# Reordering of the per-tile attention step on TensorE, VectorE and GpSimd: output projection, query features, gating, second-norm statistics and residual

A Trainium2 kernel in raw Bass, reviewed for correctness before it was run.

## The reference

~~~python
import numpy as np
import jax
import jax.numpy as jnp
def _softmax(x, axis=-1):
    return jax.nn.softmax(x, axis=axis)
def _gelu(x):
    return jax.nn.gelu(x, approximate=True)
def _silu(x):
    return jax.nn.silu(x)
def _sigmoid(x):
    return jax.nn.sigmoid(x)
def _layernorm(x, axis=-1, eps=1e-05):
    m = jnp.mean(x, axis=axis, keepdims=True)
    v = jnp.var(x, axis=axis, keepdims=True)
    return (x - m) / jnp.sqrt(v + eps)
def _scatter_add(tgt, idx, src, axis=0):
    return tgt.at[idx].add(src)
def _segment_sum(src, seg, n):
    return jax.ops.segment_sum(src, seg, n)
kernel_name = 'mk_adaln_d1_jaxref_r8_b7d60c'
def setup_inputs(seed: int=0):
    np.random.seed(seed)
    _w = jnp.asarray
    def _L0_attn_setup():
        import jax, jax.numpy as jnp
        import numpy as np
        B, T, HID = (1, 256, 256)
        H = 16
        D = HID // H
        EPS = 1e-05
        def _layer_norm(x, eps=1e-05):
            mu = jnp.mean(x, axis=-1, keepdims=True)
            var = jnp.mean((x - mu) ** 2, axis=-1, keepdims=True)
            return (x - mu) * jax.lax.rsqrt(var + eps)
        def _feature_map(x, gamma, beta):
            return _layer_norm(x * gamma + beta)
        key = jax.random.key(seed)
        ks = jax.random.split(key, 8)
        s = HID ** (-0.5)
        return {'hidden_states': jax.random.normal(ks[0], (B, T, HID), jnp.float32), 'Wq': jax.random.normal(ks[1], (HID, HID), jnp.float32) * s, 'Wk': jax.random.normal(ks[2], (HID, HID), jnp.float32) * s, 'Wv': jax.random.normal(ks[3], (HID, HID), jnp.float32) * s, 'Wo': jax.random.normal(ks[4], (HID, HID), jnp.float32) * s, 'gamma': 1.0 + 0.1 * jax.random.normal(ks[5], (D,), jnp.float32), 'beta': 0.1 * jax.random.normal(ks[6], (D,), jnp.float32)}
    _L0_attn_in = _L0_attn_setup()
    def _L0_ffn_setup():
        import jax, jax.numpy as jnp
        import numpy as np
        DIM_IN = 256
        DIM_HIDDEN = 1024
        key = jax.random.key(seed)
        k_x, k_g, k_u, k_d = jax.random.split(key, 4)
        s_in = 1.0 / np.sqrt(DIM_IN)
        s_hid = 1.0 / np.sqrt(DIM_HIDDEN)
        x = jax.random.normal(k_x, (4, 256, DIM_IN), dtype=jnp.float32)
        w_gate = jax.random.uniform(k_g, (DIM_HIDDEN, DIM_IN), jnp.float32, -s_in, s_in)
        w_up = jax.random.uniform(k_u, (DIM_HIDDEN, DIM_IN), jnp.float32, -s_in, s_in)
        w_down = jax.random.uniform(k_d, (DIM_IN, DIM_HIDDEN), jnp.float32, -s_hid, s_hid)
        return {'x': x, 'w_gate': w_gate, 'w_up': w_up, 'w_down': w_down}
    _L0_ffn_in = _L0_ffn_setup()
    _L0_c = _w((lambda *s: np.random.randn(*s).astype(np.float32) * 0.05)(4, 256))
    _L0_wmod = _w((lambda *s: np.random.randn(*s).astype(np.float32) * 0.05)(256, 6 * 256) * 256 ** (-0.5))
    _d = {'L0_attn_hidden_states': _L0_attn_in['hidden_states'], 'L0_attn_Wq': _L0_attn_in['Wq'], 'L0_attn_Wk': _L0_attn_in['Wk'], 'L0_attn_Wv': _L0_attn_in['Wv'], 'L0_attn_Wo': _L0_attn_in['Wo'], 'L0_attn_gamma': _L0_attn_in['gamma'], 'L0_attn_beta': _L0_attn_in['beta'], 'L0_ffn_w_gate': _L0_ffn_in['w_gate'], 'L0_ffn_w_up': _L0_ffn_in['w_up'], 'L0_ffn_w_down': _L0_ffn_in['w_down'], 'L0_c': _L0_c, 'L0_wmod': _L0_wmod}
    _x0 = _d['L0_attn_hidden_states']
    _d['L0_attn_hidden_states'] = jax.random.normal(jax.random.fold_in(jax.random.key(seed), 1), (4, 1024, 256), dtype=_x0.dtype)
    del _x0
    return _d
def reference(L0_attn_hidden_states, L0_attn_Wq, L0_attn_Wk, L0_attn_Wv, L0_attn_Wo, L0_attn_gamma, L0_attn_beta, L0_ffn_w_gate, L0_ffn_w_up, L0_ffn_w_down, L0_c, L0_wmod):
    def _L0_attn_ref(hidden_states, Wq, Wk, Wv, Wo, gamma, beta):
        import jax, jax.numpy as jnp
        import numpy as np
        B, T, HID = (1, 256, 256)
        H = 16
        D = HID // H
        EPS = 1e-05
        def _layer_norm(x, eps=1e-05):
            mu = jnp.mean(x, axis=-1, keepdims=True)
            var = jnp.mean((x - mu) ** 2, axis=-1, keepdims=True)
            return (x - mu) * jax.lax.rsqrt(var + eps)
        def _feature_map(x, gamma, beta):
            return _layer_norm(x * gamma + beta)
        b, t, _ = hidden_states.shape
        q = (hidden_states @ Wq.T).reshape(b, t, H, D)
        k = (hidden_states @ Wk.T).reshape(b, t, H, D)
        v = (hidden_states @ Wv.T).reshape(b, t, H, D)
        q = _feature_map(q, gamma, beta)
        k = _feature_map(k, gamma, beta)
        q = q * D ** (-0.5)
        attn = jnp.einsum('bqhd,bkhd->bhqk', q, k) ** 2
        mask = jnp.tril(jnp.ones((t, t), dtype=bool))
        attn = jnp.where(mask, attn, 0.0)
        o = jnp.einsum('bhqk,bkhd->bqhd', attn, v)
        z = jnp.sum(attn, axis=-1)
        o = o / (jnp.swapaxes(z, 1, 2)[..., None] + EPS)
        o = o.reshape(b, t, H * D)
        return o @ Wo.T
    def _L0_ffn_ref(x, w_gate, w_up, w_down):
        import jax, jax.numpy as jnp
        import numpy as np
        DIM_IN = 256
        DIM_HIDDEN = 1024
        gate = jnp.einsum('bsd,hd->bsh', x, w_gate)
        up = jnp.einsum('bsd,hd->bsh', x, w_up)
        gated = jax.nn.silu(gate) * up
        return jnp.einsum('bsh,dh->bsd', gated, w_down)
    x = L0_attn_hidden_states
    mod = (_silu(L0_c) @ L0_wmod).reshape(L0_c.shape[0], 6, 1, -1)
    sa, ca, ga, sb, cb, gb = (mod[:, 0], mod[:, 1], mod[:, 2], mod[:, 3], mod[:, 4], mod[:, 5])
    ga = (2 * (ga >= 0) - 1) * jnp.maximum(jnp.abs(ga), 0.25)
    gb = (2 * (gb >= 0) - 1) * jnp.maximum(jnp.abs(gb), 0.25)
    h = _layernorm(x, axis=-1) * (1 + ca) + sa
    x = x + ga * _L0_attn_ref(h, L0_attn_Wq, L0_attn_Wk, L0_attn_Wv, L0_attn_Wo, L0_attn_gamma, L0_attn_beta)
    h = _layernorm(x, axis=-1) * (1 + cb) + sb
    x = x + gb * _L0_ffn_ref(h, L0_ffn_w_gate, L0_ffn_w_up, L0_ffn_w_down)
    return x
_drawn_inputs = setup_inputs
def setup_inputs(seed=0):
    import zlib
    import numpy as np
    out = dict(_drawn_inputs(seed))
    spreads = {}
    factors = {}
    for name, (base, spread) in spreads.items():
        noise = np.random.default_rng([zlib.crc32(name.encode()), seed]).standard_normal(out[name].shape)
        drawn = base * np.exp(spread * noise) if base else spread * noise
        out[name] = jnp.asarray(drawn.astype(out[name].dtype))
    for name, factor in factors.items():
        out[name] = (out[name] * factor).astype(out[name].dtype)
    return out
~~~

## The kernel before

This version passed the check below.

Parts that the change does not touch are left out, as marked.

~~~python
import numpy as np
import concourse.bass as bass
from concourse import mybir
from concourse.alu_op_type import AluOpType as ALU
P = 128
BATCH, SEQ, HID = 4, 1024, 256
HEADS, D = 16, 16
FFN = 1024
LN_EPS = 1e-5
ATT_EPS = 1e-5
KT = HID // P
TILES = BATCH * SEQ // P
TPB = SEQ // P
R = D - 1
NF = R * (R + 1) // 2
PARTS = 3
DV = D + 1
PAIRS = HEADS // 2
HALF = HEADS // 2
MT = FFN // P
ST = 4
SUPERS = TILES // ST
# ... lines 23 to 51 left out
def wait(eng, sem, count):
    if isinstance(count, int) and count <= 0:
        return
    eng.wait_ge(sem, count)
def build(nc, x, w_q, w_k, w_v_t, w_o_t, gamma, beta, w_gate_t, w_up_t, w_down_t, c_t, w_mod, const32, const16, out):
# ... lines 57 to 59 left out
    ACT = mybir.ActivationFunctionType
    AX = mybir.AxisListType
    ctx = ExitStack()
    with ctx:
        def sb(name, shape, dt=F32):
            return ctx.enter_context(nc.sbuf_tensor(name, [P] + shape, dt))
        def ps(name, shape, dt=F32):
            return ctx.enter_context(nc.psum_tensor(name, [P] + shape, dt))
        def sem(name):
            return ctx.enter_context(nc.semaphore(name))
# ... lines 70 to 149 left out
        def _(sp):
# ... lines 151 to 157 left out
            for b in range(BATCH):
                sp.dma_start(xs[:, TPB * b:TPB * (b + 1), :],
                             x[SEQ * b:SEQ * (b + 1), :].rearrange("(t p) d -> p t d", p=P)).then_inc(ld_x if b else ld_x0, 16)
                if b == 0:
                    for i, w in enumerate((w_q, w_k, w_v_t, w_o_t)):
                        sp.dma_start(w_in[:, i, :, :], w.rearrange("(k p) n -> p k n", p=P)).then_inc(
                            ld_qk if i < 2 else ld_vo, 16)
                    sp.dma_start(wmod[:, :, 2 * HID:], mod[:, :, 2 * HID:]).then_inc(ld_mod2, 16)
            sp.wait_ge(pr["mods"], 2)
# ... lines 167 to 175 left out
        def split_product(out_ap, a_hi, a_lo, b_hi, b_lo, ktiles, first=True, last=True):
            mm = None
            for k in range(ktiles):
                for i, (a, b) in enumerate(((a_hi, b_hi), (a_lo, b_hi), (a_hi, b_lo))):
# ... lines 180 to 183 left out
        def _(pe):
# ... lines 185 to 206 left out
            def gate_rows():
# ... lines 208 to 210 left out
                for j, param in enumerate((2, 5)):
                    for b in range(BATCH):
                        dst = (big[1][:, b * HID:(b + 1) * HID] if j == 0 else
                               acc[:, b // 2, (b % 2) * HID:(b % 2 + 1) * HID])
                        for i in range(KT):
# ... lines 216 to 238 left out
            def o_transpose(n):
# ... lines 240 to 243 left out
                mm.then_inc(s["oTp"], 1)
            def o_project(n):
                pe.wait_ge(s["oT_hi"], n + 1)
                pe.wait_ge(s["oT_lo"], n + 1)
# ... lines 248 to 255 left out
                for h in range(HALF):
                    a, c = i * HALF + slot(h), i * HALF + h
                    mm = by_parts(acc_h[:, c, :], at_hi[:, a, :], at_lo[:, a, :], lambda p: vp[:, b, c, p, :], False, True)
                mm.then_inc(s[f"intra{i}"], 1)
            def before(n, b, i):
                wait(pe, s["o_n"], n)
                pe.wait_ge(s["ms3"], n + 1)
                pe.wait_ge(s[f"fqh{i}"], n + 1)
                pe.wait_ge(s[f"fql{i}"], n + 1)
                for h in range(HALF):
                    a, c = i * HALF + slot(h), i * HALF + h
                    mm = by_parts(acc_h[:, c, :], fq_hi[:, a, :], fq_lo[:, a, :], lambda p: ms[:, b, p, c, :],
                                  c == 0, False)
                mm.then_inc(s[f"accp{i}"], 1)
            def state_part(n, b):
                pe.wait_ge(s["v3"], n + 1)
                pe.wait_ge(s["msr"], n + 1)
                for i in range(2):
                    pe.wait_ge(s[f"fkh{i}"], n + 1)
                    pe.wait_ge(s[f"fkl{i}"], n + 1)
                    for h in range(i * HALF, (i + 1) * HALF):
                        mm = by_parts(c2_h[:, h, :], fk_hi[:, h, :], fk_lo[:, h, :], lambda p: vp[:, b, h, p, :], True, True)
                mm.then_inc(s["sdp"], 1)
            def key_features(n, i):
                wait(pe, s[f"fqh{i}"], n)
                for j in range(PAIRS // 2):
                    mm = nc.tensor.matmul(big[i][:, j * 2 * P:(j + 1) * 2 * P], kT[:, i * PAIRS // 2 + j, :], uk,
                                          start=True, stop=True)
                mm.then_inc(s[f"fk{i}p"], 1)
            def scores(n, i):
                pe.wait_ge(s[f"fkh{i}"], n + 1)
                for h in range(HALF):
                    j, e = i * PAIRS // 2 + h // 2, 64 * (h % 2)
                    mm = nc.tensor.matmul(big[i][:, slot(h) * P:(slot(h) + 1) * P], kT[e:e + 64, j, :],
                                          qT[e:e + 64, j, :], start=True, stop=True)
                mm.then_inc(s[f"sc{i}p"], 1)
            def query_features(n, i):
                pe.wait_ge(s[f"at{i}"], n + 1)
                for e in range(2):
                    mm = nc.tensor.matmul(big[i][:, e * 512:(e + 1) * 512], uq[64 * e:64 * e + 64, :],
                                          qT[64 * e:64 * e + 64, i * PAIRS // 2:(i + 1) * PAIRS // 2, :],
                                          start=True, stop=True)
                mm.then_inc(s[f"fq{i}p"], 1)
            def step(n, b, front, back, back2):
                wait(pe, s["yg"], n - 2)
                for c, x16, part, done in ((c0, q16, "q_lo", "qTp"), (c1, k16, "k_lo", "kTp")):
                    pe.wait_ge(s[part], n + 1)
                    for j in range(PAIRS):
                        mm = nc.tensor.transpose(c[:, :].bitcast(F16)[:, j * P:(j + 1) * P],
                                                 x16[:, :, :, :].rearrange("p h r d -> p (h r d)")[:, j * P:(j + 1) * P],
                                                 ident16)
                    mm.then_inc(s[done], 1)
                pe.wait_ge(s["state"], n + 1)
                if back2:
                    o_transpose(n - 2)
                if front:
                    pe.wait_ge(s["qT"], n + 1)
                    x_transpose(n + 1)
                if isinstance(n, int) and n == 0:
                    pe.wait_ge(pr["g1"], 1)
                    pe.wait_ge(pr["modt"], 4)
                pe.wait_ge(s["kT"], n + 1)
                key_features(n, 0)
                key_features(n, 1)
                if front:
                    project_qk(n + 1, 1 - b)
                project_v(n, b)
                pe.wait_ge(s["qT"], n + 1)
                scores(n, 0)
                if back:
                    before(n - 1, 1 - b, 0)
                scores(n, 1)
                if back2:
                    o_project(n - 2)
                pe.wait_ge(s["vr1"], n + 1)
                nc.tensor.matmul(c2[:, 0:HEADS * DV], mix, state[:, :, :].rearrange("p h d -> p (h d)"),
                                 start=True, stop=True).then_inc(s["msp"], 1)
                if back:
                    before(n - 1, 1 - b, 1)
                query_features(n, 0)
                if not front:
                    h2_transpose(0)
                if back:
                    inside(n - 1, 1 - b, 0)
                query_features(n, 1)
                if back:
                    inside(n - 1, 1 - b, 1)
                if front:
                    state_part(n, b)
            wg = [w[:, 0, :].rearrange("p (k n) -> p k n", k=KT) for w in (wf_hi, wf_lo)]
            wu = [w[:, 1, :].rearrange("p (k n) -> p k n", k=KT) for w in (wf_hi, wf_lo)]
            wd = [w[:, 2, :].rearrange("p (m n) -> p m n", m=MT) for w in (wf_hi, wf_lo)]
            def h2_transpose(t):
                pe.wait_ge(fb["xn2"], t + 1)
                first = isinstance(t, int) and t == 0
                for k, c in enumerate((c0, c0 if first else c1)):
                    if first and k == 1:
                        pe.wait_ge(fb["h2"], 1)
                    for i in range(ST):
                        mm = nc.tensor.transpose(c[:, i * P:(i + 1) * P], xn2[:, i, k * P:(k + 1) * P], ident)
                    mm.then_inc(fb["hTp"], 1)
            def gate_up(t, m, buf):
                b = big[m % 2]
                if isinstance(t, int) and t == 0:
                    wait(pe, fb["g"], m - 1)
                else:
                    pe.wait_ge(fb["g"], t * MT + m - 1)
                cols = slice(m * P, (m + 1) * P)
                for w, o, done in ((wg, 0, "gate"), (wu, 512, "up")):
                    split_product(b[:, o:o + 512], lambda k: w[0][:, k, cols], lambda k: w[1][:, k, cols],
                                  lambda k: h2_hi[buf][:, k, :], lambda k: h2_lo[buf][:, k, :], KT).then_inc(fb[done], 1)
            def down(t, m):
                pe.wait_ge(fb["ghi"], t * MT + m + 1)
                pe.wait_ge(fb["glo"], t * MT + m + 1)
                if m == 0:
                    wait(pe, fb["yb"], t)
                for i in range(ST):
                    tok = slice(i * P, (i + 1) * P)
                    mm = split_product(acc[:, i // 2, (i % 2) * HID:(i % 2 + 1) * HID],
                                       lambda k: g_hi[:, m % 2, tok], lambda k: g_lo[:, m % 2, tok],
                                       lambda k: wd[0][:, m, :], lambda k: wd[1][:, m, :], 1,
                                       first=m == 0 and i % 2 == 0, last=m == MT - 1)
                if m == MT - 1:
                    mm.then_inc(fb["down"], 1)
                return mm
            def super_tile(t, buf, last):
                pe.wait_ge(fb["h2hi"], t + 1)
                pe.wait_ge(fb["h2lo"], t + 1)
                for m in range(MT):
                    gate_up(t, m, buf)
                    if m > 0:
                        down(t, m - 1)
                    else:
                        down(t - 1, MT - 1)
                    if m == 3 and not last:
                        h2_transpose(t + 1)
            x_transpose(0)
            pe.wait_ge(pr["wqkhi"], 1)
            pe.wait_ge(pr["wqklo"], 1)
            pe.wait_ge(pr["rows"], 3)
            pe.wait_ge(pr["sel"], 1)
            project_qk(0, 0)
            pe.wait_ge(pr["modt"], 2)
            pe.wait_ge(ld_mod2, 16)
            modulations(((2, 4), (3, 3)))
            gate_rows()
            pe.wait_ge(pr["wvohi"], 1)
            pe.wait_ge(pr["wvolo"], 1)
            for n in range(4):
                step(n, n % 2, True, n > 0, n > 1)
            with pe.Fori(2, TILES // 2 - 1) as u:
                step(u * 2, 0, True, True, True)
                step(u * 2 + 1, 1, True, True, True)
            step(TILES - 2, 0, True, True, True)
            step(TILES - 1, 1, False, True, True)
            pe.wait_ge(fb["wfh"], 3)
            pe.wait_ge(fb["wfl"], 3)
# ... lines 413 to 416 left out
            gate_up(0, 0, 1)
            o_project(TILES - 2)
            pe.wait_ge(s["fqh1"], TILES)
            gate_up(0, 1, 1)
# ... lines 421 to 426 left out
            pe.wait_ge(s["yg"], TILES - 1)
            o_project(TILES - 1)
            down(0, 0).then_inc(fb["down0"], 1)
            down(0, 1)
# ... lines 431 to 442 left out
        def _(act):
# ... lines 444 to 472 left out
            def key_features(n, i):
# ... lines 474 to 478 left out
                nc.scalar.activation(flat(fk_hi, i, NF), src, ACT.Square).then_inc(s[f"fkh{i}"], 1)
            def query_features(n, i):
                src = big[i][:, :].rearrange("p (h n) -> p h n", h=HALF)
                act.wait_ge(s[f"fq{i}p"], n + 1)
# ... lines 483 to 486 left out
            def weights(n, i):
                act.wait_ge(s[f"sc{i}p"], n + 1)
                if isinstance(n, int) and n == 0:
                    act.wait_ge(pr["gfin"], 1)
                wait(act, s[f"atl{i}"], n)
# ... lines 492 to 497 left out
            def modulate2(t):
                wait(act, fb["h2lo"], t)
                first = isinstance(t, int) and t == 0
                for k, c in enumerate((c0, c0 if first else c1)):
                    act.wait_ge(fb["hTp"], t * 2 + k + 1)
                    nc.scalar.activation(h2[:, k, :], c[:, :], ACT.Identity, scale=modt[:, 2, k, bass.ds(t * ST, 1)],
                                         bias=modt[:, 3, k, bass.ds(t * ST, 1)]).then_inc(fb["h2"], 1)
            def silu(t, m):
                act.wait_ge(fb["gate"], t * MT + m + 1)
                if isinstance(t, int) and t == 0:
                    wait(act, fb["g"], m - 1)
                else:
                    act.wait_ge(fb["g"], t * MT + m - 1)
                nc.scalar.activation(sg[:, m % 2, :], big[m % 2][:, 0:512], ACT.Silu).then_inc(fb["sg"], 1)
            def super_tile(t, last):
                for m in range(MT):
                    silu(t, m)
                    if m == 3 and not last:
                        modulate2(t + 1)
            def step(n, b, front, back, back2):
                act.wait_ge(s["kTp"], n + 1)
                nc.scalar.activation(kT[:, :, :].rearrange("p j n -> p (j n)"), c1[:, :].bitcast(F16),
                                     ACT.Copy).then_inc(s["kT"], 1)
                if back2:
                    o_hi(n - 2)
                if front:
                    modulate(n + 1)
                key_features(n, 0)
                key_features(n, 1)
                if front:
                    head_squares(n + 1)
                act.wait_ge(s["v"], n + 1)
# ... lines 530 to 534 left out
                weights(n, 1)
                if front:
                    head_roots(n + 1)
                if not front:
                    roots(3, 0, TILES - ST)
                    modulate2(0)
                query_features(n, 0)
                query_features(n, 1)
                if not front:
                    o_hi(n - 1)
                weights_hi(n, 0)
# ... lines 546 to 556 left out
            for j in range(2):
                if j == 1:
                    roots(2, TPB, TILES)
                act.wait_ge(pr["gates"], j + 1)
                src = big[1][:, :] if j == 0 else acc[:, :, :].rearrange("p a n -> p (a n)")
                nc.scalar.activation(gtmp[1][:, j * BATCH * HID:(j + 1) * BATCH * HID], src, ACT.Abs).then_inc(pr["gabs"], 1)
            for n in range(4):
# ... lines 564 to 591 left out
        def _(dve):
# ... lines 593 to 606 left out
            dve.wait_ge(ld_small, 80)
            ts(gu, helmert, gam[:, 0:1], None, ALU.mult).then_inc(pr["gu"], 1)
            ts(bet_bc, ident, 0.0, bet[:, 0:1], ALU.mult, ALU.add).then_inc(pr["betbc"], 1)
            dve.wait_ge(pr["bias"], 1)
# ... lines 611 to 627 left out
            def modulation_rows(first, last):
                dve.wait_ge(pr["mods"], last // 2)
                for j in range(first, last):
                    src = big[0][:, j * KT * BATCH:(j + 1) * KT * BATCH].rearrange("p (k b) -> p k b", k=KT)
                    for k in range(KT):
                        a = ts(modt[:, j, k, :].rearrange("p (b t) -> p b t", b=BATCH),
                               src[:, k, :].unsqueeze(2).broadcast_to([P, BATCH, TPB]), 1.0 if j % 2 == 0 else 0.0, None,
                               ALU.add)
                    a.then_inc(pr["modt"], 1)
            def norms(time, first, last):
# ... lines 638 to 640 left out
                dve.wait_ge(nr["m"], time)
                ts(mu, d, 0.5, None, ALU.mult).then_inc(nr["mean"], 1)
                tt(a, v_e, v_o, ALU.add).then_inc(nr["v"], 1)
                dve.wait_ge(nr["mean"], time)
# ... lines 645 to 650 left out
                dve.wait_ge(nr["a"], time)
                ts(a, d, LN_EPS, None, ALU.add).then_inc(nr["ae"], 1)
                dve.wait_ge(nr["s"], time)
                nc.vector.reciprocal(d, b).then_inc(nr["y"], 1)
# ... lines 655 to 673 left out
            def head_sums(n):
# ... lines 675 to 677 left out
                ts(ra[:, :], rt[:, :], 1.0 / D, LN_EPS, ALU.mult, ALU.add).then_inc(s["ra"], 1)
            def head_norms(n, ms_of=None, b=0):
                part = [ms[:, b, i, :, :].rearrange("p h d -> p (h d)") for i in range(PARTS)]
                rest = ms_r[:, :, :].rearrange("p h d -> p (h d)")
                m = ms_of
                if n is not None:
                    dve.wait_ge(s["rs"], n + 1)
                    nc.vector.reciprocal(ry[:, :], rs[:, :]).then_inc(s["ry0"], 1)
                if m is not None:
                    dve.wait_ge(s["msp"], m + 1)
                    wait(dve, s["accp1"], m - 1)
                    ts(part[0], c2[:, 0:HEADS * DV], keep[:, bass.ds(m, 1)], None, ALU.mult).then_inc(s["ms1"], 1)
                if n is not None:
                    dve.wait_ge(s["ry0"], n + 1)
                    nc.vector.scalar_tensor_tensor(rt[:, :], ry[:, :], -0.5, ry[:, :], ALU.mult,
                                                   ALU.mult).then_inc(s["rt0"], 1)
                if m is not None:
                    dve.wait_ge(s["ms1"], m + 1)
                    dve.wait_ge(s["v3"], m + 1)
                    nc.vector.scalar_tensor_tensor(rest, c2[:, 0:HEADS * DV], keep[:, bass.ds(m, 1)], part[0],
                                                   ALU.mult, ALU.subtract).then_inc(s["msr"], 1)
                if n is not None:
                    dve.wait_ge(s["rt0"], n + 1)
                    tt(rt[:, :], rt[:, :], ra[:, :], ALU.mult).then_inc(s["rt1"], 1)
                if m is not None:
                    dve.wait_ge(s["msr"], m + 1)
                    cp(part[1], rest).then_inc(s["ms2"], 1)
                if n is not None:
                    dve.wait_ge(s["rt1"], n + 1)
                    nc.vector.scalar_tensor_tensor(rt[:, :], rt[:, :], 1.5, ry[:, :], ALU.add, ALU.mult).then_inc(s["ry"], 1)
                if m is not None:
                    dve.wait_ge(s["ms2"], m + 1)
                    tt(part[2], rest, part[1], ALU.subtract).then_inc(s["ms3"], 1)
                if n is not None:
                    dve.wait_ge(s["ry"], n + 1)
                    tt(qn[:, :, :], c0[:, :].rearrange("p (h d) -> p h d", d=D),
# ... lines 714 to 731 left out
            def normalize(n):
                dve.wait_ge(s["intra1"], n + 1)
                ts(den[:, :], acc_h[:, :, D], D * ATT_EPS, None, ALU.add).then_inc(s["den"], 1)
                dve.wait_ge(s["den"], n + 1)
                nc.vector.reciprocal(rden[:, :], den[:, :]).then_inc(s["rden"], 1)
                dve.wait_ge(s["rden"], n + 1)
                tt(o_n[:, :, :], acc_h[:, :, 0:D], rden[:, :].unsqueeze(2).broadcast_to([P, HEADS, D]),
                   ALU.mult).then_inc(s["o_n"], 1)
            def o_lo(n):
                dve.wait_ge(s["oT_hi"], n + 1)
                tt(oT_lo[:, :, :].rearrange("p k n -> p (k n)"), c2[:, 0:HID],
                   oT_hi[:, :, :].rearrange("p k n -> p (k n)").bitcast(F32), ALU.subtract).then_inc(s["oT_lo"], 1)
            def gate_y(n):
                dve.wait_ge(s["y"], n + 1)
                wait(dve, s["x1"], n)
                tt(yg[:, :], c1[:, 0:HID], gates[:, 0, bass.ds(n // TPB, 1), :].rearrange("p a d -> p (a d)"),
                   ALU.mult).then_inc(s["yg"], 1)
            def stats2(n):
                dve.wait_ge(s["x1"], n + 1)
                nc.vector.bn_stats(bn[:, bass.ds(n, 1), :].rearrange("p a d -> p (a d)"), row(n)).then_inc(s["bn2"], 1)
            def low(name, n, i, w=P):
                full, hi, lo = {"fk": (fk, fk_hi, fk_lo), "at": (at, at_hi, at_lo), "fq": (fq, fq_hi, fq_lo)}[name]
                hs = slice(i * HALF, (i + 1) * HALF)
                dve.wait_ge(s[f"{name}h{i}"], n + 1)
                tt(lo[:, hs, 0:w], full[:, hs, 0:w], hi[:, hs, 0:w], ALU.subtract).then_inc(s[f"{name}l{i}"], 1)
            def layer_norm2(t):
                wait(dve, fb["hTp"], t * 2)
                for i in range(ST):
                    a = ts(xn2[:, i, :], row(t * ST + i), mean[:, bass.ds(t * ST + i, 1)],
                           rstd[:, bass.ds(t * ST + i, 1)], ALU.subtract, ALU.mult)
                a.then_inc(fb["xn2"], 1)
            def split_h2(t, buf):
                dve.wait_ge(fb["h2"], t * 2 + 2)
                cp(h2_hi[buf], h2[:, :, :]).then_inc(fb["h2hi"], 1)
                dve.wait_ge(fb["h2hi"], t + 1)
                tt(h2_lo[buf], h2[:, :, :], h2_hi[buf].bitcast(F32), ALU.subtract).then_inc(fb["h2lo"], 1)
            def finish(t):
                dve.wait_ge(fb["down"], t + 1)
                wait(dve, fb["ob"], t)
                for i in range(ST):
                    a = tt(yb[:, i, :], acc[:, i // 2, (i % 2) * HID:(i % 2 + 1) * HID],
                           gates[:, 1, bass.ds(t // (TPB // ST), 1), :].rearrange("p a d -> p (a d)"), ALU.mult)
                a.then_inc(fb["yb"], 1)
            def gated(t, m):
                i = m % 2
                dve.wait_ge(fb["sg"], t * MT + m + 1)
                dve.wait_ge(fb["up"], t * MT + m + 1)
                tt(g[:, i, :], big[i][:, 512:1024], sg[:, i, :], ALU.mult).then_inc(fb["g"], 1)
                dve.wait_ge(fb["g"], t * MT + m + 1)
                cp(g_hi[:, i, :], g[:, i, :]).then_inc(fb["ghi"], 1)
                dve.wait_ge(fb["ghi"], t * MT + m + 1)
                tt(g_lo[:, i, :], g[:, i, :], g_hi[:, i, :].bitcast(F32), ALU.subtract).then_inc(fb["glo"], 1)
            def super_tile(t, buf, last):
                for m in range(MT):
                    gated(t, m)
                    if m == 0:
                        finish(t - 1)
                    if m == 1 and not last:
                        layer_norm2(t + 1)
                    if m == 4 and not last:
                        split_h2(t + 1, 1 - buf)
            def step(n, b, front, back, back2):
                dve.wait_ge(s["qTp"], n + 1)
                cp(qT[:, :, :].rearrange("p j n -> p (j n)"), c0[:, :].bitcast(F16)).then_inc(s["qT"], 1)
                if back:
                    low("at", n - 1, 0)
                if back2:
                    o_lo(n - 2)
                if front:
                    split_h(n + 1, 1 - b)
                if back:
                    low("at", n - 1, 1)
                low("fk", n, 0, NF)
                if front:
                    head_sums(n + 1)
                split_v(n, b)
                low("fk", n, 1, NF)
                if back2:
                    gate_y(n - 2)
                head_norms(n + 1 if front else None, n, b)
                if not front:
                    norms(3, 0, TILES - ST)
                    layer_norm2(0)
                    split_h2(0, 1)
                if front and not (isinstance(n, int) and n == TILES - 2):
                    layer_norm(n + 2)
                if back2:
                    stats2(n - 2)
                if back:
                    normalize(n - 1)
                if not front:
                    o_lo(n - 1)
                if front:
                    update_state(n)
            dve.wait_ge(pr["vp"], 1)
            dve.wait_ge(pr["fkpad"], 1)
            dve.wait_ge(pr["keep"], 1)
            dve.wait_ge(ld_x0, 16)
            stats(0, TPB)
            modulation_rows(0, 2)
            dve.wait_ge(pr["bn"], TPB)
            norms(1, 0, TPB)
            layer_norm(0)
            dve.wait_ge(pr["wqkhi"], 1)
            tt(wqk_lo[:, :, :].rearrange("p k n -> p (k n)"), big[1][:, :],
               wqk_hi[:, :, :].rearrange("p k n -> p (k n)").bitcast(F32), ALU.subtract).then_inc(pr["wqklo"], 1)
            split_h(0, 0)
            dve.wait_ge(pr["wvohi"], 1)
            tt(wvo_lo[:, :, :, :], w_in[:, 2:4, :, :], wvo_hi[:, :, :, :].bitcast(F32), ALU.subtract).then_inc(pr["wvolo"], 1)
            head_sums(0)
            head_norms(0)
            layer_norm(1)
            dve.wait_ge(ld_x, 16 * (BATCH - 1))
            stats(TPB, TILES)
            dve.wait_ge(pr["bn"], TILES)
            norms(2, TPB, TILES)
            modulation_rows(2, 4)
            for j in range(2):
                dve.wait_ge(pr["gabs"], j + 1)
                src = big[1][:, :] if j == 0 else acc[:, :, :].rearrange("p a n -> p (a n)")
                cols = slice(j * BATCH * HID, (j + 1) * BATCH * HID)
                a = ts(gtmp[0][:, cols], src, 0.0, 2.0, ALU.is_ge, ALU.mult)
            a.then_inc(pr["g1"], 1)
            b = ts(gtmp[1], gtmp[1], 0.25, None, ALU.max)
            b.then_inc(pr["g2"], 1)
            dve.wait_ge(pr["g1"], 1)
            dve.wait_ge(pr["g2"], 1)
            nc.vector.scalar_tensor_tensor(gates[:, :, :, :].rearrange("p j b n -> p (j b n)"), gtmp[0], -1.0,
                                           gtmp[1], ALU.add, ALU.mult).then_inc(pr["gfin"], 1)
            dve.wait_ge(pr["gfin"], 1)
            for n in range(4):
                step(n, n % 2, True, n > 0, n > 1)
            with dve.Fori(2, TILES // 2 - 1) as u:
                step(u * 2, 0, True, True, True)
                step(u * 2 + 1, 1, True, True, True)
            step(TILES - 2, 0, True, True, True)
            step(TILES - 1, 1, False, True, True)
            low("at", TILES - 1, 0)
            low("at", TILES - 1, 1)
            dve.wait_ge(s["fql1"], TILES)
            gate_y(TILES - 2)
            gated(0, 0)
            stats2(TILES - 2)
            gated(0, 1)
            normalize(TILES - 1)
            o_lo(TILES - 1)
            layer_norm2(1)
            gate_y(TILES - 1)
            dve.wait_ge(fb["down0"], 1)
            gated(0, 2)
            stats2(TILES - 1)
            gated(0, 3)
            gated(0, 4)
            split_h2(1, 0)
            norms(4, TILES - ST, TILES)
            for m in range(5, MT):
                gated(0, m)
            with dve.Fori(0, SUPERS // 2 - 1) as u:
                super_tile(u * 2 + 1, 0, False)
                super_tile(u * 2 + 2, 1, False)
            super_tile(SUPERS - 1, 0, True)
            finish(SUPERS - 1)
        @block.gpsimd
        def _(pool):
            nc.gpsimd.memset(tick[:, :], 0.0).then_inc(pr["tick"], 1)
            pool.wait_ge(pr["tick"], 1)
            def low_parts(n):
                pool.wait_ge(s["q_hi"], n + 1)
                nc.gpsimd.tensor_tensor(q16[:, :, 2:4, :], qn[:, 0:HEADS, :].unsqueeze(2).broadcast_to([P, HEADS, 2, D]),
                                        q16[:, :, 0:2, :], ALU.subtract).then_inc(s["q_lo"], 1)
                pool.wait_ge(s["k_hi"], n + 1)
                nc.gpsimd.tensor_tensor(k16[:, :, 1:4:2, :], qn[:, HEADS:, :].unsqueeze(2).broadcast_to([P, HEADS, 2, D]),
                                        k16[:, :, 0:4:2, :], ALU.subtract).then_inc(s["k_lo"], 1)
            def mask(n):
                for i in range(2):
                    a = at[:, i * HALF:(i + 1) * HALF, :]
                    pool.wait_ge(s[f"at{i}"], n + 1)
                    nc.gpsimd.tensor_tensor(tick[:, 2 + i:3 + i], tick[:, 0:1], tick[:, 1:2], ALU.add).then_inc(pr["tick"], 1)
                    nc.gpsimd.affine_select(out=a, in_=a, pattern=[[0, HALF], [1, P]], compare_op=ALU.is_ge, fill=0.0,
                                            base=0, channel_multiplier=-1).then_inc(s[f"am{i}"], 1)
            def residual(n):
                pool.wait_ge(s["yg"], n + 1)
                x1 = xs[:, bass.ds(n, 1), :].rearrange("p a d -> p (a d)")
                nc.gpsimd.tensor_tensor(x1, x1, yg[:, :], ALU.add).then_inc(s["x1"], 1)
            def third_v(n, b):
                pool.wait_ge(s["v2"], n + 1)
                nc.gpsimd.tensor_tensor(vp[:, b, :, 2, 0:D], v_r1, vp[:, b, :, 1, 0:D], ALU.subtract).then_inc(s["v3"], 1)
            def low_fq(n, i):
                pool.wait_ge(s[f"fqh{i}"], n + 1)
                hs = slice(i * HALF, (i + 1) * HALF)
                nc.gpsimd.tensor_tensor(fq_lo[:, hs, :], fq[:, hs, :], fq_hi[:, hs, :], ALU.subtract).then_inc(s[f"fql{i}"], 1)
            def step(n, b, front, back, back2):
                third_v(n, b)
                mask(n)
                if back2:
                    residual(n - 2)
                if front:
                    low_parts(n + 1)
                low_fq(n, 0)
                low_fq(n, 1)
            low_parts(0)
            for n in range(4):
                step(n, n % 2, True, n > 0, n > 1)
                if n < 3:
                    pool.wait_ge(fb["wfh"], n + 1)
                    nc.gpsimd.tensor_tensor(wf_lo[:, n, :], raw, wf_hi[:, n, :].bitcast(F32),
                                            ALU.subtract).then_inc(fb["wfl"], 1)
            with pool.Fori(2, TILES // 2 - 1) as u:
                step(u * 2, 0, True, True, True)
                step(u * 2 + 1, 1, True, True, True)
            step(TILES - 2, 0, True, True, True)
            step(TILES - 1, 1, False, True, True)
            residual(TILES - 2)
            residual(TILES - 1)
            def finish(t):
                pool.wait_ge(fb["yb"], t + 1)
                wait(pool, fb["stored"], t * 16)
                nc.gpsimd.tensor_tensor(ob[:, :, :], xs[:, bass.ds(t * ST, ST), :], yb[:, :, :], ALU.add).then_inc(fb["ob"], 1)
            finish(0)
            with pool.Fori(1, SUPERS) as t:
                finish(t)
def kernel(L0_attn_hidden_states, L0_attn_Wq, L0_attn_Wk, L0_attn_Wv, L0_attn_Wo, L0_attn_gamma, L0_attn_beta,
           L0_ffn_w_gate, L0_ffn_w_up, L0_ffn_w_down, L0_c, L0_wmod):
    import numpy as _np
    import concourse.bacc as _bacc
    from concourse.bass_utils import run_bass_kernel_spmd as _run
    const32, const16 = shape_constants()
    arrays = {
        "in_x": _np.asarray(L0_attn_hidden_states).reshape(BATCH * SEQ, HID),
        "in_wq": _np.asarray(L0_attn_Wq),
        "in_wk": _np.asarray(L0_attn_Wk),
        "in_wv_t": _np.asarray(L0_attn_Wv).T,
        "in_wo_t": _np.asarray(L0_attn_Wo).T,
        "in_gamma": _np.tile(_np.asarray(L0_attn_gamma), P // D).reshape(P, 1),
        "in_beta": _np.tile(_np.asarray(L0_attn_beta), P // D).reshape(P, 1),
        "in_wg_t": _np.asarray(L0_ffn_w_gate).T,
        "in_wu_t": _np.asarray(L0_ffn_w_up).T,
        "in_wd_t": _np.asarray(L0_ffn_w_down).T,
        "in_c_t": _np.asarray(L0_c).T,
        "in_wmod": _np.asarray(L0_wmod),
        "const32": const32,
        "const16": const16,
    }
    arrays = {k: _np.ascontiguousarray(a) for k, a in arrays.items()}
    nc = _bacc.Bacc("TRN2", target_bir_lowering=False, num_devices=1)
    args = [nc.dram_tensor(k, a.shape, mybir.dt.from_np(a.dtype), kind="ExternalInput").ap() for k, a in arrays.items()]
    out = nc.dram_tensor("out", (BATCH * SEQ, HID), mybir.dt.float32, kind="ExternalOutput").ap()
    build(nc, *args, out)
    r = _run(nc, [arrays], core_ids=[0])
    return r.results[0]["out"].reshape(BATCH, SEQ, HID)
~~~

## The change

The change reorders the software-pipelined step so that the critical chain for the next tile is served first. TensorE issues both query-feature matmuls earlier and moves the output projection of tile n-2 to between the two `inside` groups. VectorE runs `head_norms` before `gate_y`, and takes the second-norm statistics one tile later so that they no longer wait on a fresh residual. GpSimd makes the low parts of q and k before it adds the residual.

~~~diff
--- before.py
+++ after.py
@@ -324,21 +324,21 @@
                 scores(n, 0)
                 if back:
                     before(n - 1, 1 - b, 0)
                 scores(n, 1)
-                if back2:
-                    o_project(n - 2)
+                query_features(n, 0)
                 pe.wait_ge(s["vr1"], n + 1)
                 nc.tensor.matmul(c2[:, 0:HEADS * DV], mix, state[:, :, :].rearrange("p h d -> p (h d)"),
                                  start=True, stop=True).then_inc(s["msp"], 1)
                 if back:
                     before(n - 1, 1 - b, 1)
-                query_features(n, 0)
+                query_features(n, 1)
                 if not front:
                     h2_transpose(0)
                 if back:
                     inside(n - 1, 1 - b, 0)
-                query_features(n, 1)
+                if back2:
+                    o_project(n - 2)
                 if back:
                     inside(n - 1, 1 - b, 1)
                 if front:
                     state_part(n, b)
@@ -800,24 +800,24 @@
                 if front:
                     split_h(n + 1, 1 - b)
                 if back:
                     low("at", n - 1, 1)
+                if not isinstance(n, int) or n > 2:
+                    stats2(n - 3)
                 low("fk", n, 0, NF)
                 if front:
                     head_sums(n + 1)
                 split_v(n, b)
                 low("fk", n, 1, NF)
+                head_norms(n + 1 if front else None, n, b)
                 if back2:
                     gate_y(n - 2)
-                head_norms(n + 1 if front else None, n, b)
                 if not front:
                     norms(3, 0, TILES - ST)
                     layer_norm2(0)
                     split_h2(0, 1)
                 if front and not (isinstance(n, int) and n == TILES - 2):
                     layer_norm(n + 2)
-                if back2:
-                    stats2(n - 2)
                 if back:
                     normalize(n - 1)
                 if not front:
                     o_lo(n - 1)
@@ -869,8 +869,9 @@
             low("at", TILES - 1, 0)
             low("at", TILES - 1, 1)
             dve.wait_ge(s["fql1"], TILES)
             gate_y(TILES - 2)
+            stats2(TILES - 3)
             gated(0, 0)
             stats2(TILES - 2)
             gated(0, 1)
             normalize(TILES - 1)
@@ -922,12 +923,12 @@
                 nc.gpsimd.tensor_tensor(fq_lo[:, hs, :], fq[:, hs, :], fq_hi[:, hs, :], ALU.subtract).then_inc(s[f"fql{i}"], 1)
             def step(n, b, front, back, back2):
                 third_v(n, b)
                 mask(n)
+                if front:
+                    low_parts(n + 1)
                 if back2:
                     residual(n - 2)
-                if front:
-                    low_parts(n + 1)
                 low_fq(n, 0)
                 low_fq(n, 1)
             low_parts(0)
             for n in range(4):
~~~

## The check

The check is the build for the chip, then a run in the instruction-level simulator with its race detector on. The run must end, and the outputs must be finite and agree with the reference within bounds. The ways it can end:

A. it passes
B. a data race: two accesses to the same memory (SBUF, PSUM or DRAM) that nothing orders, a PSUM bank conflict among them
C. a semaphore race: a wait that different increments can meet, or an increment or clear that is not ordered with a wait and can change what the wait sees
D. deadlock or hang: instructions wait on each other for ever, whether the build finds the cycle, the simulator stops, or the run times out
E. NaN or inf turns up in an output or on the way
F. wrong values: finite, but they differ from the reference by more than the check allows
G. a read of memory that was never written or still holds another tile's data, or an access out of bounds
H. the build refuses the kernel: no space, an operand or instruction that the hardware rules do not allow, or a check of the builder such as low-precision accumulation
I. the chip stops the program with an error

## The review, before the run

TILES is 32, so `step` runs for n = 0..31. Only n = 31 has `front` false. In-order completion per engine is assumed, as the kernel already does by attaching an increment only to the last instruction of a group.

**c2.** The old `o_project(n - 2)` waited on `oT_hi` and `oT_lo` before the `mix` matmul overwrote `c2`; that order is gone. The matmul still waits on `vr1` at n+1. The left-out lines presumably raise `vr1` in `split_v(n, b)`, which VectorE runs after `o_lo(n - 2)`. `o_lo` itself waits on `oT_hi`, so both readers of `c2` would be finished. `state_part` still waits on `msr`. Judged safe.

**c1.** `o_project(n - 2)` writes it after `kT` at n+1 has been waited for. The step opens with `wait(pe, s["yg"], n - 2)`, so `gate_y(n - 3)` has read the old contents. Safe.

**oT_hi/oT_lo.** They are rewritten only after `o_transpose(n - 1)` in the next step, which is still behind `o_project(n - 2)` in TensorE order. Safe.

**big[0]/big[1].** `query_features(n, i)` still waits on `at{i}`. ScalarE's visible `weights` waits need only `sc{i}p`, `atl{i}` and, at n = 0, `gfin`. None of these needs the `mix` matmul. Safe.

**stats2 counts.** Steps 3..31 cover tiles 0..28, and the tail adds 29, 30 and 31, giving 32 in all. `norms(3, 0, TILES - ST)` needs tiles 0..27, which are done by step 31. `stats2(n - 3)` waits for `x1` at n-2, from `residual(n - 3)` in GpSimd step n-1. Safe.

**GpSimd.** `low_parts(n + 1)` now precedes `residual(n - 2)`. Its `q_hi`/`k_hi` inputs come from `head_norms(n + 1)`, which VectorE now runs before `gate_y`, so the two orders agree. The `q16` and `k16` transposes precede `project_qk(n + 1)` on TensorE, so the overwrite is ordered. Safe.

**Steady state, n = 2..30.** VectorE `head_norms` needs `msp`. TensorE reaches that matmul after `at0` and `vr1`, neither of which needs `gate_y`. `gate_y(n - 2)` then needs `y` from `o_project(n - 2)`, whose TensorE predecessors need `at1` and the low parts already produced. `normalize(n - 1)` follows on `intra1`. No cycle.

**Last step, n = 31. This place deserves the least trust.** With `front` false, TensorE runs `query_features(31, 1)`, `h2_transpose(0)`, `inside(30, 0, 0)`, `o_project(29)`, `inside(30, 0, 1)`.

- `h2_transpose(0)` begins with `pe.wait_ge(fb["xn2"], t + 1)`, that is `xn2 >= 1`.
- The only producer of `xn2` is `layer_norm2`. Its first call is in VectorE's `if not front:` block, after `norms(3, ...)`.
- Ahead of that block VectorE now runs `head_norms(None, 31, 1)` and then `gate_y(29)`.
- `gate_y(29)` executes `dve.wait_ge(s["y"], n + 1)`, that is `y >= 30`.
- `o_project(0)` to `o_project(28)`, in steps 2 to 30, give 29 increments. The thirtieth is `o_project(29)`, which stands behind `h2_transpose(0)` on TensorE.

TensorE therefore waits for `xn2`, which VectorE produces only after `gate_y(29)`. VectorE waits for `y`, which TensorE produces only after `h2_transpose(0)`. Both queues are in order, and no other engine produces either semaphore in the code shown. The old order avoided this because `o_project(n - 2)` came right after `scores(n, 1)`, well before `h2_transpose(0)`. The other engines then block in turn, with ScalarE's `modulate2(0)` waiting on `hTp`.

Shapes, dtypes, operands and arithmetic are unchanged, so build refusals, NaN and wrong values have little room. An earlier race report is possible only through the left-out lines, and none was found.

Chances: A 2%, B 3%, C 1%, D 92%, E 0.5%, F 0.5%, G 0.5%, H 0.25%, I 0.25%.

Forecast: D.

## The result

The version deadlocked.

~~~text
DeadlockException: Deadlock detected!
simulate(): machine quiescent with 30 timeline(s) still parked — deadlock:
  core 0 I-2581: parked on DeviceAcquire { device: Engine { engine: PE, component: WAIT_STAGE }, role: OTHER, parts: DeviceParts { mask: 65535, mode: 0 } }
  core 0 I-2581: parked on SemWait { wait: SyncWait { sync_type: semaphore, id: 230, ant_name: Some("f_xn2"), wait_mode: sem_ge_imm, wait_value: Some(1), wait_reg: None }, receive_overhead_ns: 29 }
  core 0 I-2582: parked on DeviceAcquire { device: Engine { engine: PE, component: WAIT_STAGE }, role: OTHER, parts: DeviceParts { mask: 65535, mode: 0 } }
  core 0 I-2583: parked on DeviceAcquire { device: Engine { engine: PE, component: WAIT_STAGE }, role: OTHER, parts: DeviceParts { mask: 65535, mode: 0 } }
  core 0 I-2584: parked on DeviceAcquire { device: Engine { engine: PE, component: WAIT_STAGE }, role: OTHER, parts: DeviceParts { mask: 65535, mode: 0 } }
  core 0 I-2586: parked on DeviceAcquire { device: Engine { engine: PE, component: WAIT_STAGE }, role: OTHER, parts: DeviceParts { mask: 65535, mode: 0 } }
  core 0 I-2587: parked on DeviceAcquire { device: Engine { engine: PE, component: WAIT_STAGE }, role: OTHER, parts: DeviceParts { mask: 65535, mode: 0 } }
  core 0 I-2588: parked on DeviceAcquire { device: Engine { engine: PE, component: WAIT_STAGE }, role: OTHER, parts: DeviceParts { mask: 65535, mode: 0 } }
  core 0 I-2589: parked on DeviceAcquire { device: Engine { engine: PE, component: WAIT_STAGE }, role: OTHER, parts: DeviceParts { mask: 65535, mode: 0 } }
  core 0 I-4309: parked on SemWait { wait: SyncWait { sync_type: semaphore, id: 147, ant_name: Some("nr_ae"), wait_mode: sem_ge_imm, wait_value: Some(3), wait_reg: None }, receive_overhead_ns: 8 }
  core 0 I-4311: parked on DeviceAcquire { device: Engine { engine: Activation, component: WAIT_STAGE }, role: OTHER, parts: DeviceParts { mask: 65535, mode: 0 } }
  core 0 I-4313: parked on DeviceAcquire { device: Engine { engine: Activation, component: WAIT_STAGE }, role: OTHER, parts: DeviceParts { mask: 65535, mode: 0 } }
  core 0 I-4315: parked on DeviceAcquire { device: Engine { engine: Activation, component: WAIT_STAGE }, role: OTHER, parts: DeviceParts { mask: 65535, mode: 0 } }
  core 0 I-5284: parked on SemWait { wait: SyncWait { sync_type: semaphore, id: 224, ant_name: Some("s_y"), wait_mode: sem_ge_imm, wait_value: Some(30), wait_reg: None }, receive_overhead_ns: 11 }
[cut]
~~~

## The repair

A later version passed the same check. Against the failing version:

~~~diff
--- before.py
+++ after.py
@@ -326,28 +326,28 @@
                     before(n - 1, 1 - b, 0)
                 scores(n, 1)
                 query_features(n, 0)
                 pe.wait_ge(s["vr1"], n + 1)
                 nc.tensor.matmul(c2[:, 0:HEADS * DV], mix, state[:, :, :].rearrange("p h d -> p (h d)"),
                                  start=True, stop=True).then_inc(s["msp"], 1)
                 if back:
                     before(n - 1, 1 - b, 1)
                 query_features(n, 1)
-                if not front:
-                    h2_transpose(0)
                 if back:
                     inside(n - 1, 1 - b, 0)
                 if back2:
                     o_project(n - 2)
                 if back:
                     inside(n - 1, 1 - b, 1)
                 if front:
                     state_part(n, b)
+                else:
+                    h2_transpose(0)
             wg = [w[:, 0, :].rearrange("p (k n) -> p k n", k=KT) for w in (wf_hi, wf_lo)]
             wu = [w[:, 1, :].rearrange("p (k n) -> p k n", k=KT) for w in (wf_hi, wf_lo)]
             wd = [w[:, 2, :].rearrange("p (m n) -> p m n", m=MT) for w in (wf_hi, wf_lo)]
             def h2_transpose(t):
                 pe.wait_ge(fb["xn2"], t + 1)
                 first = isinstance(t, int) and t == 0
                 for k, c in enumerate((c0, c0 if first else c1)):
                     if first and k == 1:
                         pe.wait_ge(fb["h2"], 1)
@@ -529,23 +529,23 @@
                 act.wait_ge(s["v"], n + 1)
                 wait(act, s["intra1"], n - 1)
                 wait(act, s["sdp"], n - 1)
                 nc.scalar.activation(vp[:, b, :, 0, 0:D], c2[:, 0:HID].rearrange("p (h d) -> p h d", d=D),
                                      ACT.Copy).then_inc(s["v1"], 1)
                 weights(n, 0)
                 weights(n, 1)
                 if front:
                     head_roots(n + 1)
+                query_features(n, 0)
+                query_features(n, 1)
                 if not front:
                     roots(3, 0, TILES - ST)
                     modulate2(0)
-                query_features(n, 0)
-                query_features(n, 1)
                 if not front:
                     o_hi(n - 1)
                 weights_hi(n, 0)
                 weights_hi(n, 1)
             roots(1, 0, TPB)
             act.wait_ge(pr["wqk"], 1)
             nc.scalar.activation(wqk_hi[:, :, :].rearrange("p k n -> p (k n)"), big[1][:, :], ACT.Copy).then_inc(pr["wqkhi"], 1)
             act.wait_ge(ld_vo, 32)
             nc.scalar.activation(wvo_hi[:, :, :, :], w_in[:, 2:4, :, :], ACT.Copy).then_inc(pr["wvohi"], 1)
~~~

## Which parts matter

Each of these was run through the same check:

- only the part of the repair at lines 538 to 538 (from `if not front:`) of the failing version: failed with a data race ("RaceCondition: Single-core race (core 0) / WRITE(fq) without proper synchronization with prior op WRITE(fq) which is Activation instruction #24, but this WRITE is only synchronized with Activation instructions through #22. / Prior Instruction I-3899 : ACT Activation wait:S[s_fq0p]>=1 out=[dt.float32@fq_set:[[2048, 128], [1, 1024]]] in=[dt.float32@big0_set:[[1024, 128], [1, 1024]], 0, 1, 0] func=ActivationFunctionType.Square  update:S[s_fq0]++1")
- the repair without its part at lines 541 to 542 (from `query_features(n, 0)`) of the failing version: failed with a data race ("RaceCondition: Single-core race (core 0) / WRITE(fq) without proper synchronization with prior op WRITE(fq) which is Activation instruction #24, but this WRITE is only synchronized with Activation instructions through #22. / Prior Instruction I-3899 : ACT Activation wait:S[s_fq0p]>=1 out=[dt.float32@fq_set:[[2048, 128], [1, 1024]]] in=[dt.float32@big0_set:[[1024, 128], [1, 1024]], 0, 1, 0] func=ActivationFunctionType.Square  update:S[s_fq0]++1")
- only the part of the repair at lines 335 to 336 (from `if not front:`) of the failing version: deadlocked, as before
- only the part of the repair at lines 345 to 345 (from `wg = [w[:, 0, :].rearrange("p (k n) -> p k n", k=KT) for w in (wf_hi, `) of the failing version: deadlocked, as before
- only the part of the repair at lines 541 to 542 (from `query_features(n, 0)`) of the failing version: deadlocked, as before
- the repair without its part at lines 335 to 336 (from `if not front:`) of the failing version: deadlocked, as before

## Why

**The fault.** The cycle lies in the last step, n = 31, the only call of `step` with `front` false. It involves two engines, each running its own code in order.

TensorE, in code order:
1. `query_features(n, 1)`
2. `h2_transpose(0)`, which opens with `pe.wait_ge(fb["xn2"], t + 1)`, that is `xn2 >= 1`
3. `inside(n - 1, 1 - b, 0)`
4. `o_project(n - 2)`, here tile 29

VectorE, in code order:
1. `head_norms(None, 31, 1)`
2. `gate_y(n - 2)`, tile 29, which opens with `dve.wait_ge(s["y"], n + 1)`, that is `y >= 30`
3. `norms(3, 0, TILES - ST)`
4. `layer_norm2(0)`, whose `a.then_inc(fb["xn2"], 1)` is the first increment of `xn2`

The line that raises `y` is left out. At one increment per `o_project`, tiles 0 to 28 in steps 2 to 30 give 29, and the thirtieth comes from `o_project(29)`.

TensorE, at its item 2, waits for VectorE's item 4. VectorE, at its item 2, waits for TensorE's item 4. The message shows both ends: `f_xn2` with `wait_value: Some(1)` on the PE instruction I-2581, and `s_y` with `wait_value: Some(30)` on I-5284.

The third wait, `nr_ae` at 3, is downstream. `norms(3, ...)` makes that increment, and VectorE never reaches it. ScalarE therefore appears to stop in `roots(3, 0, TILES - ST)`, whose body is left out.

**Which part of the change did it.** Moving `o_project(n - 2)` below `if not front: h2_transpose(0)` on TensorE closes the cycle. In the passing version it stood right after `scores(n, 1)`, above `h2_transpose(0)`.

The swap of `gate_y` and `head_norms` does not close it, because `gate_y(29)` already preceded `layer_norm2(0)` there. By reading, the `stats2` and `low_parts` moves have no part in it either. No run reverts these pieces one by one.

**The repair.** Its TensorE half moves `h2_transpose(0)` to the end of the step, below `o_project(29)`. Then `y` reaches 30, `gate_y(29)` passes, `layer_norm2(0)` raises `xn2`, and the transpose starts. This cures the ordering; no wait is removed or weakened. Within this repair the early call has to go: the repair without its part at lines 335 to 336, which keeps that call, still deadlocked. The late call alone deadlocked too, since the early call is still there. Removal alone also deadlocked, and by reading it leaves no `h2_transpose(0)` in the step to feed `modulate2(0)`.

The ScalarE half moves both `query_features` calls above `roots(3, ...)` and `modulate2(0)`. Its partial runs say little about the need for it. With only the insertion, or with the repair minus the deletion, ScalarE calls `query_features` twice per tile, and the race on `fq` is that doubled write. With only the deletion there is no call at all, and the TensorE cycle also remains.

**What is not settled.** No run has the whole TensorE move without the ScalarE move. In the visible lines nothing before `h2_transpose(0)` needs ScalarE's `query_features(31, i)`: `before(30, i)` uses `fqh{i}` at 31, from step 30. A smaller repair therefore appears to be the TensorE move alone, not run. The opening lines of `inside` are left out and could hold a wait that changes this.

## On a chip

A chip would hang too: the two waits are unsatisfiable, and the Trainium skill's "Debugging Trainium Hangs" names an unsatisfiable set of semaphore waits as a cause of kernel hangs. TensorE's reordering would not rescue it, since "TensorE: Matmul & The Clock Gate" says only weight loads are pulled ahead and matmuls stay in program order. No chip run is shown.

## The review in hindsight

The review was right in letter and cause. The deciding step was to walk the one call with `front` false separately from the steady state, set `h2_transpose(0)` against `o_project(29)` on TensorE and `gate_y(29)` against `layer_norm2(0)` on VectorE, and put numbers on both waits. The tool printed the same two: `xn2` at 1 and `y` at 30.

There is one small flaw. "ScalarE's `modulate2(0)` waiting on `hTp`" names the wrong wait. The tool shows `nr_ae` at 3, and the visible VectorE line `ts(a, d, LN_EPS, None, ALU.add).then_inc(nr["ae"], 1)` in `norms` sits behind `gate_y(29)`, so ScalarE would depend on VectorE before it came to `hTp`. Its `roots(3, ...)` call is printed ahead of `modulate2(0)`.

The sentence "Ahead of that block VectorE now runs `head_norms(None, 31, 1)` and then `gate_y(29)`" is true, but it does not mean that the VectorE swap contributes. `gate_y(29)` stood ahead of `layer_norm2(0)` before the change as well; the move on TensorE alone closed the cycle.

## What to carry to other kernels

When work is moved within a software-pipelined step, trace every variant of the step, above all the last one, where a flag inserts a wait that the steady state does not have. If a producer moves below a new or conditional wait, list what the engine serving that wait must finish first, and see whether that list needs the moved producer. When a repair is a move, running only its insertion or only its deletion tests a doubled or missing call, so such a run does not show whether the move is needed.
